# A change to a kernel

A Trainium2 kernel in raw Bass for eight cores. Each change is traced through the code before it is run; then its result is given, and at the end why.

## The reference

~~~python
import numpy as np
import jax
import jax.numpy as jnp
def _softmax(x, axis=-1):
    return jax.nn.softmax(x, axis=axis)
def _gelu(x):
    return jax.nn.gelu(x, approximate=True)
def _silu(x):
    return jax.nn.silu(x)
def _sigmoid(x):
    return jax.nn.sigmoid(x)
def _layernorm(x, axis=-1, eps=1e-5):
    m = jnp.mean(x, axis=axis, keepdims=True)
    v = jnp.var(x, axis=axis, keepdims=True)
    return (x - m) / jnp.sqrt(v + eps)
def _scatter_add(tgt, idx, src, axis=0):
    return tgt.at[idx].add(src)
def _segment_sum(src, seg, n):
    return jax.ops.segment_sum(src, seg, n)
kernel_name = 'mk_seq_preln_d1_jaxref_1024_0b9fb0'
def setup_inputs(seed: int = 0):
    np.random.seed(seed)
    _w = jnp.asarray
    def _L0_attn_setup():
        import jax, jax.numpy as jnp
        import numpy as np
        D_MODEL = 1024
        NUM_HEADS = 16
        HEAD_DIM = D_MODEL // NUM_HEADS
        BATCH = 4
        SEQ = 2048
        def circulant(x, c, b):
            d = c.shape[0]
            y = jnp.fft.irfft(jnp.fft.rfft(x, axis=-1) * jnp.fft.rfft(c), n=d, axis=-1)
            return y + b
        key = jax.random.key(seed)
        ks = jax.random.split(key, 9)
        scale = 1.0 / np.sqrt(D_MODEL)
        inp = {'x': jax.random.normal(ks[0], (BATCH, SEQ, D_MODEL), dtype=jnp.float32), 'wq_c': jax.random.normal(ks[1], (D_MODEL,), dtype=jnp.float32) * scale, 'wq_b': jnp.zeros((D_MODEL,), dtype=jnp.float32), 'wk_c': jax.random.normal(ks[2], (D_MODEL,), dtype=jnp.float32) * scale, 'wk_b': jnp.zeros((D_MODEL,), dtype=jnp.float32), 'wv_c': jax.random.normal(ks[3], (D_MODEL,), dtype=jnp.float32) * scale, 'wv_b': jnp.zeros((D_MODEL,), dtype=jnp.float32), 'wo_c': jax.random.normal(ks[4], (D_MODEL,), dtype=jnp.float32) * scale, 'wo_b': jnp.zeros((D_MODEL,), dtype=jnp.float32)}
        return inp
    _L0_attn_in = _L0_attn_setup()
    def _L0_ffn_setup():
        import jax, jax.numpy as jnp
        import numpy as np
        B, S, D = (1, 2048, 1024)
        E, K, F = (8, 2, 1408)
        NS = 2
        SCALE = 2.5
        def _swiglu_mlp(x, wg, wu, wd):
            return jax.nn.silu(x @ wg) * (x @ wu) @ wd
        key = jax.random.key(seed)
        ks = jax.random.split(key, 8)
        s = 0.02
        return {'hidden_states': jax.random.normal(ks[0], (B, S, D), jnp.float32), 'gate_w': jax.random.normal(ks[1], (E, D), jnp.float32) * s, 'w_gate': jax.random.normal(ks[2], (E, D, F), jnp.float32) * s, 'w_up': jax.random.normal(ks[3], (E, D, F), jnp.float32) * s, 'w_down': jax.random.normal(ks[4], (E, F, D), jnp.float32) * s, 'sw_gate': jax.random.normal(ks[5], (D, F * NS), jnp.float32) * s, 'sw_up': jax.random.normal(ks[6], (D, F * NS), jnp.float32) * s, 'sw_down': jax.random.normal(ks[7], (F * NS, D), jnp.float32) * s}
    _L0_ffn_in = _L0_ffn_setup()
    _d = {
        "L0_attn_x": _L0_attn_in["x"],
        "L0_attn_wq_c": _L0_attn_in["wq_c"],
        "L0_attn_wq_b": _L0_attn_in["wq_b"],
        "L0_attn_wk_c": _L0_attn_in["wk_c"],
        "L0_attn_wk_b": _L0_attn_in["wk_b"],
        "L0_attn_wv_c": _L0_attn_in["wv_c"],
        "L0_attn_wv_b": _L0_attn_in["wv_b"],
        "L0_attn_wo_c": _L0_attn_in["wo_c"],
        "L0_attn_wo_b": _L0_attn_in["wo_b"],
        "L0_ffn_gate_w": _L0_ffn_in["gate_w"],
        "L0_ffn_w_gate": _L0_ffn_in["w_gate"],
        "L0_ffn_w_up": _L0_ffn_in["w_up"],
        "L0_ffn_w_down": _L0_ffn_in["w_down"],
        "L0_ffn_sw_gate": _L0_ffn_in["sw_gate"],
        "L0_ffn_sw_up": _L0_ffn_in["sw_up"],
        "L0_ffn_sw_down": _L0_ffn_in["sw_down"],
    }
    _x0 = _d["L0_attn_x"]
    _d["L0_attn_x"] = jax.random.normal(jax.random.fold_in(jax.random.key(seed), 1), (4, 4096, 1024), dtype=_x0.dtype)
    del _x0
    return _d
def reference(L0_attn_x, L0_attn_wq_c, L0_attn_wq_b, L0_attn_wk_c, L0_attn_wk_b, L0_attn_wv_c, L0_attn_wv_b, L0_attn_wo_c, L0_attn_wo_b, L0_ffn_gate_w, L0_ffn_w_gate, L0_ffn_w_up, L0_ffn_w_down, L0_ffn_sw_gate, L0_ffn_sw_up, L0_ffn_sw_down):
    def _L0_attn_ref(x, wq_c, wq_b, wk_c, wk_b, wv_c, wv_b, wo_c, wo_b):
        import jax, jax.numpy as jnp
        import numpy as np
        D_MODEL = 1024
        NUM_HEADS = 16
        HEAD_DIM = D_MODEL // NUM_HEADS
        BATCH = 4
        SEQ = 2048
        def circulant(x, c, b):
            d = c.shape[0]
            y = jnp.fft.irfft(jnp.fft.rfft(x, axis=-1) * jnp.fft.rfft(c), n=d, axis=-1)
            return y + b
        bs, seq_len, dm = x.shape
        Q = circulant(x, wq_c, wq_b)
        K = circulant(x, wk_c, wk_b)
        V = circulant(x, wv_c, wv_b)
        Q = Q.reshape(bs, seq_len, NUM_HEADS, HEAD_DIM)
        K = K.reshape(bs, seq_len, NUM_HEADS, HEAD_DIM)
        V = V.reshape(bs, seq_len, NUM_HEADS, HEAD_DIM)
        scale = HEAD_DIM ** (-0.5)
        attn_logits = jnp.einsum('bqhd,bkhd->bhqk', Q, K) * scale
        attn_weights = jax.nn.softmax(attn_logits, axis=-1)
        out_heads = jnp.einsum('bhqk,bkhd->bqhd', attn_weights, V)
        out_merge = out_heads.reshape(bs, seq_len, dm)
        out = circulant(out_merge, wo_c, wo_b)
        return out
    def _L0_ffn_ref(hidden_states, gate_w, w_gate, w_up, w_down, sw_gate, sw_up, sw_down):
        import jax, jax.numpy as jnp
        import numpy as np
        B, S, D = (1, 2048, 1024)
        E, K, F = (8, 2, 1408)
        NS = 2
        SCALE = 2.5
        def _swiglu_mlp(x, wg, wu, wd):
            return jax.nn.silu(x @ wg) * (x @ wu) @ wd
        identity = hidden_states
        x = hidden_states.reshape(-1, hidden_states.shape[-1])
        T = x.shape[0]
        logits = x.astype(jnp.float32) @ gate_w.astype(jnp.float32).T
        scores = jax.nn.softmax(logits, axis=-1)
        topk_w, topk_i = jax.lax.top_k(scores, K)
        topk_w = topk_w / (topk_w.sum(-1, keepdims=True) + 1e-20) * SCALE
        combine = jnp.zeros((T, E), jnp.float32).at[jnp.arange(T)[:, None], topk_i].set(topk_w)
        g = jax.nn.silu(jnp.einsum('td,edf->etf', x, w_gate)) * jnp.einsum('td,edf->etf', x, w_up)
        expert_out = jnp.einsum('etf,efd->etd', g, w_down)
        y = jnp.einsum('te,etd->td', combine, expert_out).astype(x.dtype)
        y = y.reshape(identity.shape)
        return y + _swiglu_mlp(identity, sw_gate, sw_up, sw_down)
    x = L0_attn_x
    x = x + _L0_attn_ref(_layernorm(x, axis=-1), L0_attn_wq_c, L0_attn_wq_b, L0_attn_wk_c, L0_attn_wk_b, L0_attn_wv_c, L0_attn_wv_b, L0_attn_wo_c, L0_attn_wo_b)
    x = x + _L0_ffn_ref(_layernorm(x, axis=-1), L0_ffn_gate_w, L0_ffn_w_gate, L0_ffn_w_up, L0_ffn_w_down, L0_ffn_sw_gate, L0_ffn_sw_up, L0_ffn_sw_down)
    return x
~~~

## The kernel

This version passes the check below. Parts that the changes do not touch are left out, as marked.

~~~python
import numpy as np
import ml_dtypes
from contextlib import ExitStack
import concourse.bass as bass
import concourse.mybir as mybir
from concourse.bass_utils import run_bass_kernel_spmd
F32 = mybir.dt.float32
BF16 = mybir.dt.bfloat16
U32 = mybir.dt.uint32
I32 = mybir.dt.int32
AF = mybir.ActivationFunctionType
ALU = mybir.AluOpType
AX = mybir.AxisListType
SEQ, OWN, D = 4096, 2048, 1024
NDT = 8
NH, HD, NPAIR = 16, 64, 8
NTF, NTO = 32, 16
NCH = 4
E, F, FS = 8, 1408, 2816
NFT, NFS = 11, 22
# ... lines 21 to 23 left out
TS = 256
NSUB = TS // 128
NT = (2 * OWN + E * (TS - 1)) // TS
TPE = OWN // TS
TILE = [i // 2 + (i % 2) * ((NT + 1) // 2) for i in range(NT)]
GU_CUT = [(0, 4), (4, 4), (8, 3)]
DN_CUT = [(0, 6), (6, 5)]
NSTEP = NPAIR * NCH
NUNIT = 32 * NSTEP
# ... lines 33 to 38 stand in the diff
        if g < NCH:
            yield g
        yield 4 + g
        yield from range(12 + 4 * g, 16 + 4 * g)
PROJ = list(proj_order())
def fill_jobs():
    for tt in range(4):
        for half in range(2):
# ... lines 47 to 50 left out
    for tt in range(4):
# ... lines 52 to 64 left out
        for pr in range(2):
# ... lines 66 to 70 left out
def fill_value(cc, kind, a=0, b=0):
    return NFILL * cc + FILL_NO[kind, a, b] + 1
def slot_value(cc, kind, a=0, b=0):
    return NPJ + fill_value(cc, kind, a, b)
def paced(costs, units, first, last):
    upto, m, spent, total = [], 0, 0, sum(costs)
# ... lines 77 to 101 left out
    for kind, _, _, k, _ in FILL:
        if kind in BANKED and at < FILL_UPTO[32 * p + kt]:
# ... lines 104 to 106 left out
def build_program():
# ... lines 108 to 121 left out
    swdn_f = nc.dram_tensor("swdn", [4, 128, NFS * 256], F32, kind="ExternalInput").ap()
    swgu = nc.dram_tensor("swgub", [NFS, 128, 2 * NDT * 128], BF16, kind="Internal").ap()
    swdn = nc.dram_tensor("swdnb", [4, 128, NFS * 256], BF16, kind="Internal").ap()
    kd = nc.dram_tensor("kd", [NPAIR, 128, SEQ], BF16, kind="Internal").ap()
# ... lines 126 to 137 stand in the diff
            return En(nc.semaphore(name))
        consts = En(nc.sbuf_tensor("consts", [128, 8], F32))
        C_EPS = consts[:, 0:1]
# ... lines 141 to 143 left out
        identB = En(nc.sbuf_tensor("identB", [128, 128], BF16))
        before = En(nc.sbuf_tensor("before", [128, 128], BF16))
        onesB = En(nc.sbuf_tensor("onesB", [128, 128], BF16))
# ... lines 147 to 153 left out
        region = En(nc.sbuf_tensor("region", [128, E], F32))
        eidx = En(nc.sbuf_tensor("eidx", [128, E], F32))
        ones8 = En(nc.sbuf_tensor("ones8", [128, E], F32))
        tsk = En(nc.sbuf_tensor("tsk", [128, TPE], F32))
        tidx = En(nc.sbuf_tensor("tidx", [128, NT], F32))
        prow = En(nc.sbuf_tensor("prow", [128, NSUB], F32))
        pint = En(nc.sbuf_tensor("pint", [128, 1], I32))
        sel = [En(nc.sbuf_tensor(f"sel{k}", [128, NTO, E], F32)) for k in range(2)]
# ... lines 162 to 168 stand in the diff
        rka = En(nc.sbuf_tensor("rka", [128, NTO, E], F32))
        rkb = En(nc.sbuf_tensor("rkb", [128, NTO, E], F32))
        rm = [En(nc.sbuf_tensor(f"rm{k}", [128, NTO], F32)) for k in range(4)]
        ez = lg
        mask = En(nc.sbuf_tensor("mask", [128, NTO, E], BF16))
# ... lines 174 to 179 stand in the diff
        lnv = En(nc.sbuf_tensor("lnv", [128, NTO], F32))
        rs2 = En(nc.sbuf_tensor("rs2", [128, NTO], F32))
        nm2 = En(nc.sbuf_tensor("nm2", [128, NTO], F32))
        spot = (nc.sbuf_base + 63) // 64 * 64
        def place(name, shape, dt):
            nonlocal spot
            t = nc.alloc_sbuf_tensor_at(name, shape, dt, offset=spot)
            size = 4 if dt == F32 else 2
            for n in shape[1:]:
                size *= n
            spot += size
            return t
# ... lines 192 to 199 left out
        core_end = spot
        xnT = place("xnT", [128, NDT, SEQ], BF16)
        cqp = [place(f"cqp{i}", [128, NDT, 128], BF16) for i in range(2)]
        ckp = [place(f"ckp{i}", [128, NDT, 128], BF16) for i in range(2)]
        cvp = [place(f"cvp{i}", [128, NDT, 128], BF16) for i in range(2)]
        xst_at = spot
        xst = place("xst", [128, 12, D], F32)
# ... lines 207 to 217 stand in the diff
        sprod = place("sprod", [128, NFS, 512], BF16)
        gth = place("gth", [128, 2, 512], BF16)
        ghs = place("ghs", [128, 2, 512], BF16)
        sst_at = spot
        sst = [place(f"sst{i}", [128, 2, 256], F32) for i in range(4)]
        x1c_at = spot
        x1c = place("x1c", [128, 4, D], F32)
        shared_end = spot
        assert spot <= 229344, spot
        egu, edn = [[], []], [[], []]
        spot = core_at
# ... lines 229 to 233 left out
        spot = core_end
        for k, (f0, n) in enumerate(GU_CUT):
            egu[1].append(place(f"egu1{k}", [128, 2, NDT, n * 128], BF16))
        for k, (f0, n) in enumerate(DN_CUT):
            edn[1].append(place(f"edn1{k}", [128, n, D], BF16))
        xeT = [place(f"xeT{i}", [128, NDT, TS], BF16) for i in range(2)]
# ... lines 240 to 252 stand in the diff
        psPb = [psP[i][:].bitcast(BF16) for i in range(2)]
        psOv = psO[:].rearrange("p (h x) -> p h x", x=512)[:, :, 0:260].rearrange(
            "p h (q e) -> p h q e", e=65)
        psT = [psS[i // 2][:, 512 * (i % 2):512 * (i % 2) + 512].bitcast(BF16) for i in range(4)]
        psGU = [psS[i // 2][:, 512 * (i % 2):512 * (i % 2) + 512] for i in range(4)]
        psD = [psO[:, 512 * i:512 * i + 512] for i in range(2)]
        set_up = sem("set_up")
        bias_in, gw_in = sem("bias_in"), sem("gw_in")
        xa_in = [sem(f"xa_in{i}") for i in range(3)]
        var1, rs1_ok, nm1_ok, norm1, tr1 = sem("var1"), sem("rs1_ok"), sem("nm1_ok"), sem("norm1"), sem("tr1")
        xnt_v, xnt_s = sem("xnt_v"), sem("xnt_s")
        v_ones, zero_ok = sem("v_ones"), sem("zero_ok")
        wq_in = [sem(f"wq_in{i}") for i in range(2)]
        wk_in = [sem(f"wk_in{i}") for i in range(2)]
        wv_in = [sem(f"wv_in{i}") for i in range(2)]
        proj, fill, slot_ev = sem("proj"), sem("fill"), sem("slot_ev")
        turned, turn_ev = sem("turned"), sem("turn_ev")
        qk, ex, pv = sem("qk"), sem("ex"), sem("pv")
        o_inv, o_rows = sem("o_inv"), sem("o_rows")
        kv_st = [sem(f"kv_st{i}") for i in range(2)]
        kv_in = [sem(f"kv_in{i}") for i in range(2)]
        sh_cast = sem("sh_cast")
        co_in, bo_in, x_in, bo_add = sem("co_in"), sem("bo_in"), sem("x_in"), sem("bo_add")
# ... lines 276 to 288 stand in the diff
        xtr, xe_ev = sem("xtr"), sem("xe_ev")
# ... lines 290 to 299 stand in the diff
        @blk.gpsimd
        def _(e):
            e.memset(consts[:, 0:1], EPS)
# ... lines 303 to 330 left out
            for i in range(E):
                e.memset(rev8[:, i:i + 1], float(E - i))
                e.memset(region[:, i:i + 1], float(OWN * i))
                e.memset(eidx[:, i:i + 1], float(i))
            for i in range(TPE):
# ... lines 336 to 341 stand in the diff
            e.memset(zero[:], 0.0).then_inc(zero_ok, 1)
            for p in range(2, NPAIR):
                load_pair(p)
# ... lines 345 to 350 left out
            def add_bo(cc):
                e.wait_ge(x_in, 16 * (cc + 1))
                for tt in range(4):
# ... lines 354 to 359 stand in the diff
                    for k in range(2):
                        e.indirect_dma_start(
                            out=xs, out_offset=bass.IndirectOffsetOnAxis(ap=pos_i[:, 4 * cc + tt, k:k + 1], axis=0),
                            in_=xn2r[:, tt, :], in_offset=None).then_inc(sc_st, 16)
            e.wait_ge(bo_in, 16)
            add_bo(0)
            for cc in range(LAST):
                scatter(cc)
                add_bo(cc + 1)
                for q in range(4):
                    for pr in range(2):
                        k = 2 * q + pr
# ... lines 372 to 378 stand in the diff
                f0, n = GU_CUT[k]
                if i >= 2:
                    e.wait_ge(u_mm, NFT * (i - 2) + f0 + n)
                e.indirect_dma_start(
                    out=egu[i % 2][k][:].rearrange("p a t f -> p (a t f)"), out_offset=None, in_=wgu[k],
                    in_offset=bass.IndirectOffsetOnAxis(ap=widx[:, i:i + 1], axis=0),
                    bounds_check=last_row, oob_is_err=False).then_inc(egu_in[i % 2][k], 16)
            def load_expert_dn(i, k):
                if i >= 2:
                    e.wait_ge(down, 2 * NSUB * (i - 1))
                e.indirect_dma_start(
                    out=edn[i % 2][k][:].rearrange("p f d -> p (f d)"), out_offset=None, in_=wdn[k],
                    in_offset=bass.IndirectOffsetOnAxis(ap=widx[:, i:i + 1], axis=0),
                    bounds_check=last_row, oob_is_err=False).then_inc(edn_in[i % 2][k], 16)
            def load_tokens(i):
                for s in range(NSUB):
# ... lines 395 to 403 stand in the diff
            e.wait_ge(fill, fill_value(LAST, "out", 3, 1))
            for k in range(len(GU_CUT)):
                load_expert_gu(0, k)
# ... lines 407 to 409 left out
            e.wait_ge(tab_ok, 2)
            e.wait_ge(sc_st, 16 * 8 * NCH)
            e.wait_ge(slot_ev, slot_value(LAST, "up", NFS - 1))
            for i in range(4):
                e.wait_ge(sst_st[i], 16 * 2 * LAST)
# ... lines 415 to 419 left out
            e.wait_ge(fill, fill_value(LAST, "down", 2, 1))
            load_expert_dn(1, 1)
            e.wait_ge(acc_st, 16 * NCH)
            load_tokens(2)
            load_tokens(3)
            for i in range(2, NT):
                if 4 <= i + 2 < NT:
# ... lines 427 to 447 stand in the diff
                if g >= 3:
                    e.wait_ge(norm1, 4 * (g - 2))
                e.dma_start(out=xst[:, (4 * g) % 12:(4 * g) % 12 + 4, :],
                            in_=xr[4 * g:4 * g + 4].rearrange("t p d -> p t d")).then_inc(xa_in[g % 3], 16)
            for p in range(NPAIR):
# ... lines 453 to 458 left out
                for k in range(2 * p, 2 * p + 2):
                    e.dma_start(out=xs[1024 * k:1024 * (k + 1)].rearrange("(p r) d -> p (r d)", p=128),
                                in_=zero[:]).then_inc(xs_zero, 16)
# ... lines 462 to 470 left out
            def load_x(cc):
                e.dma_start(out=x1c[:], in_=xr[4 * cc:4 * cc + 4].rearrange("t p d -> p t d")).then_inc(x_in, 16)
# ... lines 473 to 478 left out
            def load_swd(cc, q):
                k = 4 * cc + q
                if k >= 2:
                    e.wait_ge(fill, fill_value((k - 2) // 4, "down", (k - 2) % 4, 1))
# ... lines 483 to 485 left out
                    load_swg(cc, f)
                for q in range(2):
                    load_swd(cc, q)
# ... lines 489 to 495 stand in the diff
                    load_x(cc + 1)
                if kind == "up" and a + NSWG < NFS:
                    load_swg(cc, a + NSWG)
# ... lines 499 to 505 left out
            e.wait_ge(xs_zero, 16 * NZERO)
# ... lines 507 to 513 left out
                    for kind, a, b, _, _ in FILL_ENDS[32 * (n % NPAIR) + kt]:
                        after_job(cc, kind, a, b)
            first_loads(LAST)
# ... lines 517 to 542 stand in the diff
            begun = 0
            def take_bank():
                nonlocal begun
# ... lines 546 to 553 left out
            def project(p, m):
# ... lines 555 to 565 left out
                if j < 4:
                    ins = e.matmul(pj[:], cqp[b][:, dt, :], xnT[:, dt, j * 512:(j + 1) * 512],
                                   start=(dt == 0), stop=(dt == NDT - 1))
                elif j < 12:
                    kc = j - 4
                    ins = e.matmul(pj[:], ckp[b][:, dt, :], xnT[:, dt, kc * 512:(kc + 1) * 512],
                                   start=(dt == 0), stop=(dt == NDT - 1))
                else:
                    kt = j - 12
                    ins = e.matmul(pj[:, 0:128], xnT[:, dt, kt * 128:(kt + 1) * 128], cvp[b][:, dt, :],
                                   start=(dt == 0), stop=(dt == NDT - 1))
                if dt == NDT - 1:
                    ins.then_inc(proj, 1)
# ... lines 579 to 587 left out
            for g in range(NG):
                for t in range(4 * g, 4 * g + 4):
# ... lines 590 to 592 left out
                    for dt in range(NDT):
                        ins = e.transpose(psT[t % 4][:, dt * 128:(dt + 1) * 128],
                                          xnst[:, t % 4, dt * 128:(dt + 1) * 128], identB[:])
                    ins.then_inc(tr1, 1)
# ... lines 597 to 599 left out
            def values(u):
# ... lines 601 to 604 left out
                for h in range(2):
                    for qb in range(4):
                        ins = e.matmul(psO[:, 512 * h + 65 * qb:512 * h + 65 * qb + 65],
# ... lines 608 to 610 left out
                ins.then_inc(pv, 1)
            def turn_rows(n):
# ... lines 613 to 615 left out
                for qb in range(4):
                    ins = e.transpose(psPb[b][:, 128 * qb:128 * qb + 128], orow[:, n % 2, qb, :], identB[:])
                ins.then_inc(turned, 1)
                free_at[b] = (turn_ev, n + 1)
            def fill_step(cc, i, k):
# ... lines 621 to 646 left out
                if kind == "out":
                    q0 = a * 128
                    ins = e.matmul(ps[:], outT[cc % 2][:, k, q0:q0 + 128], co_sb[:, k, b * 512:(b + 1) * 512],
                                   start=(k == 0), stop=(k == 7))
                elif kind == "turn":
                    ins = e.transpose(psPb[bank][:, k * 128:(k + 1) * 128], xn2r[:, a, k * 128:(k + 1) * 128],
                                      identB[:])
                elif kind == "logit":
                    tt, dt = k // 8, k % 8
                    ins = e.matmul(ps[:, tt * 8:tt * 8 + 8], xn2T[:, dt, tt * 128:(tt + 1) * 128],
                                   gw_sb[:, dt, :], start=(dt == 0), stop=(dt == NDT - 1))
                elif kind == "rank":
                    tt = k // 2
                    T = 4 * cc + tt
                    if k == 8:
                        ins = e.matmul(ps[:, 32:40], onesB[:], cum[:, T, :], start=True, stop=True)
                    elif k % 2 == 0:
                        ins = e.matmul(ps[:, tt * 8:tt * 8 + 8], before[:], mask[:, T, :], start=True, stop=False)
                    else:
                        ins = e.matmul(ps[:, tt * 8:tt * 8 + 8], onesB[:], cum[:, T, :], start=False, stop=True)
                elif kind in ("gate", "up"):
                    ins = e.matmul(ps[:], swg[(NFS * cc + a) % NSWG][:, 1 if kind == "up" else 0, k, :], xn2T[:, k, :],
                                   start=(k == 0), stop=(k == 7))
                else:
                    tt, f = k // NFS, k % NFS
# ... lines 672 to 674 left out
                    ins = e.matmul(ps[:, tt * 256:tt * 256 + 256], sprod[:, f, q0:q0 + 128],
# ... lines 676 to 829 left out
        def _(e):
            nstep = 0
            def step(ins):
                nonlocal nstep
                nstep += 1
                ins.then_inc(vstep, 1)
                e.wait_ge(vstep, nstep)
            def wide(ap, like):
                return bass.broadcast_tensor_aps(like, ap)[1]
# ... lines 839 to 871 left out
            for g in range(NG):
                e.wait_ge(xa_in[g % 3], 16 * (g // 3 + 1))
                for t in range(4 * g, 4 * g + 4):
                    for half in range(2):
                        ins = e.bn_stats(st6[:, t % 4, 6 * half:6 * half + 6],
# ... lines 877 to 881 left out
                e.scalar_tensor_tensor(nm1[:, Ts], mv1[:, Ts, 0], -1.0, rs1[:, Ts], ALU.mult,
                                       ALU.mult).then_inc(nm1_ok, 1)
# ... lines 884 to 890 left out
            def normalise(n):
# ... lines 892 to 898 left out
                e.tensor_tensor(orow[:, n % 2].rearrange("p q (h d) -> p h q d", d=64), o, r,
                                ALU.mult).then_inc(o_rows, 1)
            def columns_out(n, bank):
# ... lines 902 to 905 left out
                e.tensor_scalar(outT[c % 2][:, p, :], psPb[bank][:, 0:512],
                                biasT[:, 2 * NDT + p:2 * NDT + p + 1], None, ALU.add).then_inc(turn_ev, 1)
            def route_choose(cc, ps):
# ... lines 909 to 930 left out
                T = 4 * cc + 3
                e.tensor_tensor(cum[:, T + 1, :], cum[:, T, :], mask[:, T, :], ALU.add).then_inc(mask_ok, 1)
                e.tensor_tensor(ez[:, Ts, :], lg[:, Ts, :], per(rm[0]), ALU.subtract).then_inc(logit_ok, 1)
                e.tensor_tensor(rm[3][:, Ts], rm[2][:, Ts], rm[0][:, Ts], ALU.subtract).then_inc(logit_ok, 1)
            def route_place(cc, ps):
# ... lines 936 to 939 left out
                e.tensor_tensor(a, wide(region[:].rearrange("p (o e) -> p o e", o=1), a),
                                ps[:, 0:32].rearrange("p (t e) -> p t e", e=E), ALU.add).then_inc(slot_ev, 1)
# ... lines 942 to 946 left out
                e.tensor_copy(pos_i[:, Ts, 1], posf[1][:, Ts]).then_inc(pos_ok, 1)
            def route_weigh(cc):
                Ts = slice(4 * cc, 4 * cc + 4)
                e.wait_ge(exp_ok, 2 * cc + 2)
                step(e.reduce_sum(rm[1][:, Ts], ez[:, Ts, :], axis=AX.X))
                step(e.scalar_tensor_tensor(rm[1][:, Ts], rm[1][:, Ts], 1e-20, rm[3][:, Ts], ALU.mult, ALU.add))
                step(e.tensor_scalar(rm[1][:, Ts], rm[1][:, Ts], 1.0, None, ALU.add))
# ... lines 954 to 963 stand in the diff
                                     wide(tsk[:].rearrange("p (o k) -> p o k", o=1), tk[:]), ALU.is_gt))
                step(e.reduce_sum(ntile[:], tk[:], axis=AX.X))
# ... lines 966 to 971 stand in the diff
                def per_expert(ap):
                    return wide(ap[:].rearrange("p (o e) -> p o e", o=1), a)
                step(e.tensor_tensor(a, per_expert(upto), per_tile(ti[1]), ALU.is_le))
# ... lines 975 to 978 left out
                step(e.tensor_tensor(ti[0][:, 2:NT], ti[2][:, 2:NT], ti[2][:, 0:NT - 2], ALU.is_equal))
                step(e.scalar_tensor_tensor(ti[4][:, 2:NT], ti[0][:, 2:NT], float(E * 128), ti[4][:, 2:NT],
                                            ALU.mult, ALU.add))
# ... lines 982 to 1014 stand in the diff
                Ts = slice(4 * cc, 4 * cc + 4)
                if kind in BANKED:
# ... lines 1017 to 1019 left out
                if kind == "out":
                    e.wait_ge(bo_add, 4 * cc + a + 1)
                    x1 = x1c[:, a, b * 512:(b + 1) * 512]
                    e.tensor_tensor(x1, x1, ps[:], ALU.add).then_inc(slot_ev, 1)
# ... lines 1024 to 1027 left out
                elif kind == "norm":
                    e.wait_ge(rs_ok, 2 * cc + 2)
                    step(e.scalar_tensor_tensor(nm2[:, Ts], mv[:, Ts, 0], -1.0, rs2[:, Ts], ALU.mult, ALU.mult))
                    if cc >= 1:
# ... lines 1032 to 1038 stand in the diff
                                  psb.rearrange("p (dt c2) -> p dt c2", c2=128)).then_inc(slot_ev, 1)
                elif kind == "logit":
                    route_choose(cc, ps)
# ... lines 1042 to 1045 left out
                elif kind == "gate":
                    e.wait_ge(th_ok, NFS * cc + a + 1)
                    e.scalar_tensor_tensor(ghs[:, a % 2, :], gth[:, a % 2, :], 1.0, ps[:], ALU.add,
                                           ALU.mult).then_inc(slot_ev, 1)
                elif kind == "up":
                    e.wait_ge(slot_ev, slot_value(cc, "gate", a))
                    e.scalar_tensor_tensor(sprod[:, a, :], ghs[:, a % 2, :], 0.5, ps[:], ALU.mult,
                                           ALU.mult).then_inc(slot_ev, 1)
                elif kind == "down":
                    k = 2 * a + b
                    if cc == LAST:
                        x1 = x1c[:, 2 * b:2 * b + 2, 256 * a:256 * a + 256]
                        e.tensor_tensor(x1, x1, ps[:].rearrange("p (t d) -> p t d", d=256), ALU.add).then_inc(slot_ev, 1)
                    else:
                        if cc or k >= 4:
                            e.wait_ge(sst_st[k % 4], 16 * (2 * cc + k // 4))
# ... lines 1062 to 1085 left out
            def token_columns(i):
                for s in range(NSUB):
# ... lines 1088 to 1090 left out
                        e.wait_ge(u_mm, NFT * (i - 1))
                    elif m == 0:
                        for k in range(4):
# ... lines 1094 to 1099 stand in the diff
                for f in range(NFT):
                    j = NFT * i + f
                    if f == 0 and i >= 2:
                        e.wait_ge(down, 2 * NSUB * (i - 1))
                    e.wait_ge(g_silu, j + 1)
                    e.wait_ge(u_mm, j + 1)
                    e.tensor_tensor(eprod[b][:, f, :], egs[:, j % 2, :], psGU[(2 * j + 1) % 4][:, 0:TS],
                                    ALU.mult).then_inc(prod_ev, 1)
                if i + 1 < NT:
                    token_columns(i + 1)
                for s in range(NSUB):
                    r = NSUB * i + s
                    if r >= 4:
                        e.wait_ge(y_st[r % 4], 16 * (r // 4))
# ... lines 1114 to 1128 stand in the diff
    idx = (np.arange(D)[None, :] - np.arange(D)[:, None]) % D
    return np.ascontiguousarray(c[idx])
def _biasT(b):
# ... lines 1132 to 1138 left out
def make_inputs(inputs):
# ... lines 1140 to 1142 left out
    base = {
# ... lines 1144 to 1147 left out
        "bT": np.ascontiguousarray(np.concatenate(
            [_biasT(inputs["L0_attn_wq_b"]), _biasT(inputs["L0_attn_wk_b"]),
             _biasT(inputs["L0_attn_wv_b"]), _biasT(inputs["L0_attn_wo_b"])],
            axis=1)),
# ... lines 1152 to 1182 left out
~~~

## The check

Each version is built for the chip and then run in the instruction-level simulator with its race detector on. The run must end, and the outputs must be finite and agree with the reference within bounds. A version can fail by a data race, a semaphore race, a deadlock, NaN or inf, wrong values, a read of memory that it has not written, or a refusal by the build. The simulator fills memory that was never written with NaN and refuses most reads of bytes that still belong to an earlier tile. The race detector takes semaphore waits and drains, with what follows from them, as order. Queue order serves between TensorE's matmuls and transposes, except in the row-tile case below; on another engine it does not order a compute instruction's write after an earlier compute instruction's read, whatever the distance. It also counts as data races, when nothing orders them, two engines on one PSUM bank and 32-partition quadrant, reads included; two matmuls from different row tiles of one tiling mode into one bank and quadrant; and two Pool instructions in which different Q7 cores both read or both write the same 16 partitions, the cores being counted from each operand's start partition. A wait on an engine's compute instruction covers its earlier compute instructions. Most reads of SBUF or PSUM bytes last written under another tensor's name are refused, padding included.

## Change 1, to the kernel above

~~~diff
--- before.py
+++ after.py
@@ -33,6 +33,7 @@
 NPJ = PJOBS * NPAIR
 TURN_AT = 6
 NXG = 8
+DW = D + 32
 NSWG = 5
 def proj_order():
     for g in range(NG):
@@ -126,12 +127,9 @@
     vd = nc.dram_tensor("vd", [NPAIR, 128, 32 * 130], BF16, kind="Internal").ap()
     qd = nc.dram_tensor("qd", [NPAIR, 128, OWN], BF16, kind="Internal").ap()
     out = nc.dram_tensor("out", [OWN, D], F32, kind="ExternalOutput").ap()
-    accd = nc.dram_tensor("accd", [NCH, 4, 128, D], F32, kind="Internal").ap()
-    xs = nc.dram_tensor("xs", [E * OWN, D], BF16, kind="Internal").ap()
-    yd = nc.dram_tensor("yd", [NT * TS, D], F32, kind="Internal").ap()
+    xs = nc.dram_tensor("xs", [E * OWN, DW], BF16, kind="Internal").ap()
     xr = xf.rearrange("(t p) d -> t p d", p=128)
     outr = out.rearrange("(t p) d -> t p d", p=128)
-    ydr = yd.rearrange("(t p) d -> t p d", p=128)
     with ExitStack() as ctx:
         En = ctx.enter_context
         def sem(name):
@@ -162,7 +160,7 @@
         posf = [En(nc.sbuf_tensor(f"posf{k}", [128, NTO], F32)) for k in range(2)]
         wtok = [En(nc.sbuf_tensor(f"wtok{k}", [128, NTO], F32)) for k in range(2)]
         pos_i = En(nc.sbuf_tensor("pos_i", [128, NTO, 2], U32))
-        ypos_i = En(nc.sbuf_tensor("ypos_i", [128, NTO, 2], U32))
+        tokf = En(nc.sbuf_tensor("tokf", [128, NTO], F32))
         widx = En(nc.sbuf_tensor("widx", [128, NT], U32))
         xidx = En(nc.sbuf_tensor("xidx", [128, NT, NSUB], U32))
         lg = En(nc.sbuf_tensor("lg", [128, NTO, E], F32))
@@ -174,6 +172,12 @@
         cum = En(nc.sbuf_tensor("cum", [128, NTO + 1, E], BF16))
         te = [En(nc.sbuf_tensor(f"te{k}", [128, E], F32)) for k in range(4)]
         tk = En(nc.sbuf_tensor("tk", [128, E, TPE], F32))
+        again = En(nc.sbuf_tensor("again", [128, NT], F32))
+        onehot = En(nc.sbuf_tensor("onehot", [128, NT, E], F32))
+        padf = En(nc.sbuf_tensor("padf", [128, NT, NSUB], F32))
+        wrow8 = En(nc.sbuf_tensor("wrow8", [128, 3 * E], F32))
+        wrow = En(nc.sbuf_tensor("wrow", [128, 4], F32))
+        oidx = En(nc.sbuf_tensor("oidx", [128, NXG], U32))
         ti = [En(nc.sbuf_tensor(f"ti{k}", [128, NT], F32)) for k in range(5)]
         st6 = En(nc.sbuf_tensor("st6", [128, 4, 12], F32))
         mv = En(nc.sbuf_tensor("mv", [128, NTO, 2], F32))
@@ -207,11 +211,11 @@
         xnst = place("xnst", [128, 4, D], BF16)
         assert spot <= 229344, spot
         spot = xst_at
-        zero = place("zero", [128, 8 * D], BF16)
+        zero = place("zero", [128, 8 * DW], BF16)
         spot = core_end
         co_sb = place("co_sb", [128, NDT, D], BF16)
         bo_sb = place("bo_sb", [128, D], F32)
-        xn2r = place("xn2r", [128, 4, D], BF16)
+        xn2r = place("xn2r", [128, 4, DW], BF16)
         xn2T = place("xn2T", [128, NDT, 512], BF16)
         swg = [place(f"swg{i}", [128, 2, NDT, 128], BF16) for i in range(NSWG)]
         swd = [place(f"swd{i}", [128, NFS, 256], BF16) for i in range(2)]
@@ -240,13 +244,8 @@
         eprod = [place(f"eprod{i}", [128, NFT, TS], BF16) for i in range(2)]
         egs = place("egs", [128, 2, TS], BF16)
         yst = [place(f"yst{i}", [128, D], F32) for i in range(4)]
-        xg = [place(f"xg{s}", [128, D], BF16) for s in range(NXG)]
-        assert spot - (NXG - 4) * 2 * D <= x1c_at and spot <= shared_end, (spot, x1c_at)
-        assert (NT - 2) % 2 == 1
-        spot = core_end
-        acc = [place(f"acc{i}", [128, D], F32) for i in range(4)]
-        yk = [[place(f"yk{i}{k}", [128, D], F32) for k in range(2)] for i in range(4)]
-        assert spot <= core_end + 67584
+        xg = [place(f"xg{s}", [128, DW], BF16) for s in range(NXG)]
+        assert spot - (NXG - 4) * 2 * DW <= x1c_at and spot <= shared_end, (spot, x1c_at)
         psS = [En(nc.psum_tensor(f"psS{i}", [128, 1024], F32)) for i in range(2)]
         psO = En(nc.psum_tensor("psO", [128, 1024], F32))
         psP = [En(nc.psum_tensor(f"psP{i}", [128, 512], F32)) for i in range(2)]
@@ -276,13 +275,13 @@
         vstep = sem("vstep")
         var_ok, rs_ok, norm2 = sem("var_ok"), sem("rs_ok"), sem("norm2")
         logit_ok, exp_ok, mask_ok = sem("logit_ok"), sem("exp_ok"), sem("mask_ok")
-        pos_ok, sc_st, xs_zero = sem("pos_ok"), sem("sc_st"), sem("xs_zero")
+        pos_ok, w_ok, sc_st, xs_zero = sem("pos_ok"), sem("w_ok"), sem("sc_st"), sem("xs_zero")
         swg_in = [sem(f"swg_in{i}") for i in range(NSWG)]
         swd_in = [sem(f"swd_in{i}") for i in range(2)]
         th_ok = sem("th_ok")
         acc_st = sem("acc_st")
         sst_st = [sem(f"sst_st{i}") for i in range(4)]
-        tab_ok, ypos_ok = sem("tab_ok"), sem("ypos_ok")
+        tab_ok, row_ok = sem("tab_ok"), sem("row_ok")
         egu_in = [[sem(f"egu_in{b}{k}") for k in range(len(GU_CUT))] for b in range(2)]
         edn_in = [[sem(f"edn_in{b}{k}") for k in range(len(DN_CUT))] for b in range(2)]
         xg_in = [sem(f"xg_in{s}") for s in range(NXG)]
@@ -290,10 +289,6 @@
         g_mm, u_mm, g_silu, prod_ev = sem("g_mm"), sem("u_mm"), sem("g_silu"), sem("prod_ev")
         down, y_ev = sem("down"), sem("y_ev")
         y_st = [sem(f"y_st{i}") for i in range(4)]
-        acc_in = [sem(f"acc_in{i}") for i in range(4)]
-        yk_in = [[sem(f"yk_in{i}{k}") for k in range(2)] for i in range(4)]
-        o_add = sem("o_add")
-        o_st = [sem(f"o_st{i}") for i in range(4)]
         NZERO = E * OWN // 1024
         LAST = NCH - 1
         blk = En(nc.Block())
@@ -336,6 +331,8 @@
                 e.memset(tsk[:, i:i + 1], float(TS * i))
             for i in range(NT):
                 e.memset(tidx[:, i:i + 1], float(TILE[i]))
+            for T in range(NTO):
+                e.memset(tokf[:, T:T + 1], float(128 * T))
             e.iota(pint[:], pattern=[[0, 1]], base=0, channel_multiplier=1).then_inc(set_up, 1)
             e.dma_start(out=gw_sb[:], in_=gwT.rearrange("(t p) e -> p t e", p=128)).then_inc(gw_in, 16)
             e.wait_ge(norm1, NTF)
@@ -354,6 +351,7 @@
                     e.tensor_tensor(x1c[:, tt, :], x1c[:, tt, :], bo_sb[:], ALU.add).then_inc(bo_add, 1)
             def scatter(cc):
                 e.wait_ge(pos_ok, cc + 1)
+                e.wait_ge(w_ok, 2 * cc + 2)
                 if cc == 0:
                     e.wait_ge(xs_zero, 16 * NZERO)
                 for tt in range(4):
@@ -372,7 +370,7 @@
                         e.wait_ge(slot_ev, slot_value(cc, "down", q, pr))
                         if k == 0:
                             e.wait_ge(acc_st, 16 * (cc + 1))
-                        e.dma_start(out=accd[cc, 2 * pr:2 * pr + 2, :, 256 * q:256 * q + 256].rearrange("t p d -> p t d"),
+                        e.dma_start(out=outr[4 * cc + 2 * pr:4 * cc + 2 * pr + 2, :, 256 * q:256 * q + 256].rearrange("t p d -> p t d"),
                                     in_=sst[k % 4][:], accum_op=ALU.add).then_inc(sst_st[k % 4], 16)
             last_row = e.to_reg(E * 128 - 1)
             def load_expert_gu(i, k):
@@ -395,9 +393,25 @@
                     m = NSUB * i + s
                     if m >= NXG:
                         e.wait_ge(xtr, m - NXG + 1)
+                        e.wait_ge(row_ok, m - NXG + 1)
                     e.indirect_dma_start(
                         out=xg[m % NXG][:], out_offset=None, in_=xs,
                         in_offset=bass.IndirectOffsetOnAxis(ap=xidx[:, i, s:s + 1], axis=0)).then_inc(xg_in[m % NXG], 16)
+            last_token = e.to_reg(OWN - 1)
+            def add_rows(i):
+                if i == 0:
+                    e.wait_ge(acc_st, 16 * NCH)
+                    for k in range(4):
+                        e.wait_ge(sst_st[k], 16 * 2 * LAST)
+                else:
+                    for r in range(NSUB * (i - 1), NSUB * i):
+                        e.wait_ge(y_st[r % 4], 16 * (r // 4 + 1))
+                for r in range(NSUB * i, NSUB * (i + 1)):
+                    e.wait_ge(y_ev, 2 * (r + 1))
+                    e.indirect_dma_start(
+                        out=out, out_offset=bass.IndirectOffsetOnAxis(ap=oidx[:, r % NXG:r % NXG + 1], axis=0),
+                        in_=yst[r % 4][:], in_offset=None, bounds_check=last_token, oob_is_err=False,
+                        compute_op=ALU.add).then_inc(y_st[r % 4], 16)
             scatter(LAST)
             e.wait_ge(tab_ok, 1)
             e.wait_ge(pv, NUNIT)
@@ -427,21 +441,13 @@
                     load_tokens(i + 2)
                 for k in range(len(GU_CUT)):
                     load_expert_gu(i, k)
+                add_rows(i - 2)
                 for k in range(len(DN_CUT)):
                     load_expert_dn(i, k)
-            e.wait_ge(ypos_ok, 1)
-            e.wait_ge(down, 2 * NSUB * (NT - 1))
+            add_rows(NT - 2)
+            add_rows(NT - 1)
             for i in range(4):
                 e.wait_ge(y_st[i], 16 * ((NT * NSUB + 3 - i) // 4))
-            for T in range(NTO):
-                if T >= 4:
-                    e.wait_ge(o_add, T - 3)
-                for k in range(2):
-                    e.indirect_dma_start(
-                        out=yk[T % 4][k][:], out_offset=None, in_=yd,
-                        in_offset=bass.IndirectOffsetOnAxis(ap=ypos_i[:, T, k:k + 1], axis=0)).then_inc(yk_in[T % 4][k], 16)
-            for i in range(4):
-                e.wait_ge(o_st[i], 16 * (NTO // 4))
         @blk.sync
         def _(e):
             for g in range(NG):
@@ -489,7 +495,7 @@
             def after_job(cc, kind, a, b):
                 if kind == "rows" and cc < LAST:
                     e.wait_ge(slot_ev, slot_value(cc, "out", 3, 1))
-                    e.dma_start(out=accd[cc].rearrange("t p d -> p t d"), in_=x1c[:]).then_inc(acc_st, 16)
+                    e.dma_start(out=outr[4 * cc:4 * cc + 4].rearrange("t p d -> p t d"), in_=x1c[:]).then_inc(acc_st, 16)
                 if kind == "wts" and cc < LAST:
                     e.wait_ge(norm2, 4 * (cc + 1))
                     e.wait_ge(acc_st, 16 * (cc + 1))
@@ -517,26 +523,8 @@
             for kind, a, b, _, _ in FILL:
                 after_job(LAST, kind, a, b)
             e.wait_ge(slot_ev, slot_value(LAST, "down", 3, 1))
-            e.dma_start(out=accd[LAST].rearrange("t p d -> p t d"), in_=x1c[:]).then_inc(acc_st, 16)
-            for m in range(NT * NSUB):
-                e.wait_ge(y_ev, 2 * (m + 1))
-                e.dma_start(out=ydr[NSUB * TILE[m // NSUB] + m % NSUB], in_=yst[m % 4][:]).then_inc(y_st[m % 4], 16)
-            def load_acc(T):
-                e.dma_start(out=acc[T % 4][:], in_=accd[T // 4, T % 4]).then_inc(acc_in[T % 4], 16)
-            e.wait_ge(down, 2 * NSUB * (NT - 1))
+            e.dma_start(out=outr[4 * LAST:4 * LAST + 4].rearrange("t p d -> p t d"), in_=x1c[:]).then_inc(acc_st, 16)
             e.wait_ge(acc_st, 16 * NCH)
-            for i in range(4):
-                e.wait_ge(sst_st[i], 16 * 2 * LAST)
-            for T in range(4):
-                load_acc(T)
-            for T in range(NTO):
-                e.wait_ge(o_add, T + 1)
-                e.dma_start(out=outr[T], in_=acc[T % 4][:]).then_inc(o_st[T % 4], 16)
-                if T + 4 < NTO:
-                    e.wait_ge(o_st[T % 4], 16 * (T // 4 + 1))
-                    load_acc(T + 4)
-            for i in range(4):
-                e.wait_ge(o_st[i], 16 * (NTO // 4))
         @blk.tensor
         def _(e):
             free_at = [None, None]
@@ -954,10 +942,25 @@
                 step(e.reciprocal(rm[1][:, Ts], rm[1][:, Ts]))
                 step(e.tensor_scalar(wtok[0][:, Ts], rm[1][:, Ts], 2.5, None, ALU.mult))
                 step(e.tensor_tensor(wtok[1][:, Ts], rm[3][:, Ts], wtok[0][:, Ts], ALU.mult))
+                a, b = rka[:, Ts, :], rkb[:, Ts, :]
+                for k, ap in enumerate((a, b)):
+                    step(e.tensor_tensor(ap, sel[k][:, Ts, :],
+                                         wide(wtok[k][:, Ts].rearrange("p (t o) -> p t o", o=1), a), ALU.mult))
+                if cc == 0:
+                    step(e.tensor_copy(prow[:, 0:1], pint[:]))
+                step(e.tensor_tensor(a, a, b, ALU.add))
+                for k in range(3):
+                    part = xn2r[:, :, D + E * k:D + E * k + E]
+                    step(e.tensor_copy(part, a))
+                    if k < 2:
+                        step(e.tensor_tensor(a, a, part, ALU.subtract))
+                like = xn2r[:, :, D + 24:D + 28]
+                e.tensor_copy(like, wide(tokf[:, Ts].rearrange("p (t o) -> p t o", o=1), like)).then_inc(w_ok, 1)
+                e.tensor_copy(xn2r[:, :, D + 28:DW],
+                              wide(prow[:, 0:1].rearrange("p (t o) -> p t o", o=1), like)).then_inc(w_ok, 1)
             def tile_table():
-                cnt, ntile, upto, t0 = te[0], te[1], te[2], te[3]
+                cnt, ntile, upto = te[0], te[1], te[2]
                 a, b = (bo_sb[:, k * NT * E:(k + 1) * NT * E].rearrange("p (i e) -> p i e", e=E) for k in range(2))
-                step(e.tensor_copy(prow[:, 0:1], pint[:]))
                 for s in range(1, NSUB):
                     step(e.tensor_scalar(prow[:, s:s + 1], prow[:, 0:1], float(128 * s), None, ALU.add))
                 step(e.tensor_tensor(tk[:], wide(cnt[:].rearrange("p (e o) -> p e o", o=1), tk[:]),
@@ -966,6 +969,7 @@
                 step(e.tensor_tensor_scan(upto[:], ones8[:], ntile[:], 0.0, ALU.mult, ALU.add))
                 step(e.tensor_scalar(ti[0][:, 0:1], upto[:, 7:8], -1.0, None, ALU.add))
                 step(e.tensor_scalar(ti[1][:], tidx[:], ti[0][:, 0:1], None, ALU.min))
+                step(e.tensor_tensor(again[:], tidx[:], ti[1][:], ALU.is_gt))
                 yield
                 def per_tile(ap):
                     return wide(ap[:].rearrange("p (i o) -> p i o", o=1), a)
@@ -982,33 +986,22 @@
                 e.tensor_copy(widx[:], ti[4][:]).then_inc(tab_ok, 1)
                 yield
                 step(e.tensor_tensor(ti[3][:], ti[1][:], ti[3][:], ALU.subtract))
-                step(e.tensor_tensor(a, per_expert(eidx), per_tile(ti[2]), ALU.is_equal))
-                step(e.tensor_tensor(b, a, per_expert(cnt), ALU.mult))
+                step(e.tensor_tensor(onehot[:], per_expert(eidx), per_tile(ti[2]), ALU.is_equal))
+                step(e.tensor_tensor(b, onehot[:], per_expert(cnt), ALU.mult))
                 e.wait_ge(tab_ok, 1)
                 step(e.reduce_sum(ti[4][:], b, axis=AX.X))
                 step(e.tensor_scalar(ti[4][:], ti[4][:], -1.0, None, ALU.add))
                 step(e.tensor_scalar(ti[3][:], ti[3][:], float(TS), None, ALU.mult))
+                step(e.scalar_tensor_tensor(ti[3][:], again[:], float(OWN), ti[3][:], ALU.mult, ALU.add))
                 yield
                 tis = bo_sb[:, 512:512 + NT * NSUB].rearrange("p (i s) -> p i s", s=NSUB)
                 for s in range(NSUB):
                     step(e.tensor_scalar(tis[:, :, s], ti[3][:], prow[:, s:s + 1], None, ALU.add))
+                    step(e.tensor_tensor(padf[:, :, s], tis[:, :, s], ti[4][:], ALU.is_gt))
                     step(e.tensor_tensor(tis[:, :, s], tis[:, :, s], ti[4][:], ALU.min))
                     step(e.scalar_tensor_tensor(tis[:, :, s], ti[2][:], float(OWN), tis[:, :, s], ALU.mult, ALU.add))
+                step(e.tensor_scalar(padf[:], padf[:], float(OWN), None, ALU.mult))
                 e.tensor_copy(xidx[:], tis).then_inc(tab_ok, 1)
-                yield
-                step(e.tensor_tensor(t0[:], upto[:], ntile[:], ALU.subtract))
-                step(e.tensor_scalar(t0[:], t0[:], float(TS), None, ALU.mult))
-                step(e.tensor_tensor(t0[:], t0[:], region[:], ALU.subtract))
-                yield
-                for k in range(2):
-                    step(e.tensor_tensor(rka[:], sel[k][:], wide(t0[:].rearrange("p (o e) -> p o e", o=1), rka[:]),
-                                         ALU.mult))
-                    step(e.reduce_sum(rm[1][:], rka[:], axis=AX.X))
-                    step(e.tensor_tensor(posf[k][:], posf[k][:], rm[1][:], ALU.add))
-                    ins = e.tensor_copy(ypos_i[:, :, k], posf[k][:])
-                    if k == 1:
-                        ins.then_inc(ypos_ok, 1)
-                    yield
             rest = tile_table()
             def after_job(cc, kind, a, b):
                 nonlocal taken
@@ -1032,7 +1025,7 @@
                         e.wait_ge(sc_st, 16 * 8 * cc)
                     for tt in range(4):
                         T = 4 * cc + tt
-                        e.tensor_scalar(xn2r[:, tt, :], x1c[:, tt, :], rs2[:, T:T + 1], nm2[:, T:T + 1],
+                        e.tensor_scalar(xn2r[:, tt, 0:D], x1c[:, tt, :], rs2[:, T:T + 1], nm2[:, T:T + 1],
                                         ALU.mult, ALU.add).then_inc(norm2, 1)
                 elif kind == "turn":
                     e.tensor_copy(xn2T[:, :, a * 128:(a + 1) * 128],
@@ -1094,6 +1087,13 @@
                             e.wait_ge(sst_st[k], 16 * 2 * LAST)
                     e.tensor_copy(xeT[i % 2][:, :, s * 128:(s + 1) * 128],
                                   psPb[m % 2].rearrange("p (dt c2) -> p dt c2", c2=128)).then_inc(xe_ev, 1)
+                    x = xg[m % NXG]
+                    parts = x[:, D:D + 24].rearrange("p (k e) -> p k e", e=E)
+                    step(e.tensor_tensor(wrow8[:].rearrange("p (k e) -> p k e", e=E), parts,
+                                         wide(onehot[:, i:i + 1, :], parts), ALU.mult))
+                    step(e.reduce_sum(wrow[:, m % 4:m % 4 + 1], wrow8[:], axis=AX.X))
+                    e.scalar_tensor_tensor(oidx[:, m % NXG:m % NXG + 1], x[:, D + 24:D + 25], padf[:, i, s:s + 1],
+                                           x[:, D + 28:D + 29], ALU.add, ALU.add).then_inc(row_ok, 1)
             token_columns(0)
             for i in range(NT):
                 b = i % 2
@@ -1114,15 +1114,8 @@
                     for half in range(2):
                         n = 2 * r + half
                         e.wait_ge(down, n + 1)
-                        e.tensor_copy(yst[r % 4][:, half * 512:(half + 1) * 512], psD[n % 2]).then_inc(y_ev, 1)
-            for T in range(NTO):
-                e.wait_ge(acc_in[T % 4], 16 * (T // 4 + 1))
-                for k in range(2):
-                    e.wait_ge(yk_in[T % 4][k], 16 * (T // 4 + 1))
-                step(e.scalar_tensor_tensor(acc[T % 4][:], yk[T % 4][0][:], wtok[0][:, T:T + 1], acc[T % 4][:],
-                                            ALU.mult, ALU.add))
-                e.scalar_tensor_tensor(acc[T % 4][:], yk[T % 4][1][:], wtok[1][:, T:T + 1], acc[T % 4][:],
-                                       ALU.mult, ALU.add).then_inc(o_add, 1)
+                        e.tensor_scalar(yst[r % 4][:, half * 512:(half + 1) * 512], psD[n % 2],
+                                        wrow[:, r % 4:r % 4 + 1], None, ALU.mult).then_inc(y_ev, 1)
     return nc
 def _circulant(c):
     c = np.asarray(c, np.float32)
~~~

### Trace

1. Diff in order.
 - `DW = D + 32` = 1056. `accd` and `yd` go; `xs` rows become DW wide.
 - `ypos_i` goes; `tokf`, `again`, `onehot`, `padf`, `wrow8`, `wrow`, `oidx` come.
 - `zero`, `xn2r` and `xg` widen; `acc` and `yk` go.
 - Semaphores `w_ok` and `row_ok` come; `ypos_ok`, `acc_in`, `yk_in`, `o_add`, `o_st` go.
 - Pool: `tokf` memsets, a `w_ok` wait in `scatter`, accumulation into `outr`, a `row_ok` wait in `load_tokens`, and `add_rows`.
 - Sync: stores go to `outr`; the final combine goes.
 - Vector: `route_weigh` packs weights and token number into `xn2r`; `tile_table` makes `again`, `onehot`, `padf`; `token_columns` makes `wrow` and `oidx`; `yst` is scaled by `wrow`.

2. Space. NT = (4096+2040)//256 = 23. New tensors: 64+92+736+184+96+16+32 = 1220 B, less 128 for `ypos_i`, so core_end rises by about 1092 B. The largest phase after core_end is 65536+12288+49152+8192 = 135168 B, unchanged. Core sizes are left out, so the total against 229344 cannot be formed; growth is small.

3. Overlaps relative to core_end. `xn2r` grows by 256 B: 20480–28928. Then `swg` is 37120–57600, `swd` to 80128, `sprod` to 102656, `gth` and `ghs` to 106752, `sst` to 114944, `x1c` to 131328. In the expert phase `xeT` starts at 67584, `yst` is 88064–104448, `xg0..3` 104448–112896, and `xg4..7` end at 121344. The assert compares 112896 <= 114944 and 121344 <= 131328: both hold. `xg0..3` end exactly where `sst3` begins, and the four `sst_st` waits come before.
 `edn1[1]` (57344) newly touches the last 256 B of `swg[4]`; its load follows `fill_value(LAST, "down", 2, 1)`, after every "up" matmul. `edn1[0]` (45056) newly touches the end of `swg[1]`; its load line is left out. `slot_value(LAST, "up", NFS - 1)` is waited for nearby. `xg4` lies in `sst3` and `x1c`, after `acc_st, 16 * NCH`.

4. `xs` zeroing. 16 DMAs of 1024 rows viewed as [128, 8·DW] match `zero` [128, 8·DW]. Its 16896 B fit inside the 49152 B of `xst`, after `norm1, NTF`.

5. Is every column of `xn2r` written before `scatter` reads it? `norm` writes 0:1024; the three parts write D..D+24; the last two copies write D+24..28 and D+28..32. `scatter` waits `w_ok` 2cc+2, i.e. the last copy, which covers earlier Vector work. Rewriting for cc+1 follows `e.wait_ge(sc_st, 16 * 8 * cc)` in `norm`. Covered.

6. Packing values. `a` is weight times one-hot; part 0 is the bf16 rounding, and two residues follow, each in a `step`. `tokf` is 128·T with T ≤ 15 and `prow` is 0..127, both exact in bf16. `prow[:, 0:1]` is written at cc == 0, before its use and before `tile_table`. Shapes: [128,4,1] and [128,1,1] broadcast to [128,4,4]. Reuse of `rka` and `rkb` is safe against `route_place`, since `route_weigh` opens with a stepped `reduce_sum` and the last reads of `a` are stepped. `tokf` is memset before the `set_up` increment, and before the `bo_add` increments that the Vector waits for in the "out" job.

7. `tile_table`. For repeated tiles `again` = 1, so `ti[3]` gains 2048 and every row exceeds cnt-1 ≤ 2047: `padf` is 1, then 2048. For partly filled tiles, rows past cnt-1 are padded likewise. The index is clamped afterwards, so `xidx` stays valid. `oidx` = 128T + 2048 + p for padding is at least 2048 > `last_token` = 2047, so dropped under `oob_is_err=False`. Duplicates created by clamping therefore never write. `bo_sb` scratch uses 368 elements plus 512..558, disjoint; `onehot` has its own storage. The driver of `rest` is left out; how it treats the smaller number of yields is unseen.

8. `token_columns`, m = 0, 7, 45. The Vector reads `xg[m % 8]` after evacuating the transpose, so the PE's wait for `xg_in` precedes it, if the left-out `xtr` wait stands where the PSUM read needs it. Reuse of `xg` at m = 8 waits `xtr` 1 and `row_ok` 1; all reads of x finish before or with that increment.

9. `wrow[m % 4]`: can m = 4 (tile 2) overwrite a value still read by `yst` of r = 0? Vector order is products(1), `token_columns(2)`, `yst(1)`; `yst(0)` precedes products(1). Between `yst(0)` and the `reduce_sum` stands a stepped `tensor_tensor`, whose wait covers earlier instructions. So the old read is ordered, and tile 1 uses slots 2 and 3.

10. `oidx[m % 8]`: m = 8 (tile 4) overwrites the offsets of the DMA for r = 0. `token_columns(4)` runs in iteration 3; `yst(2)`, before it, waited `y_st[0]` ≥ 16 for r = 4, which is the DMA r = 0. For m = 9, r = 5 waited for r = 1. In general row m-8 was awaited at r = m-4. The reader `add_rows` waits `y_ev` 2(r+1), later on Vector than the `oidx` write.

11. Accumulation order in `out`. The Trainium skill's DMA page warns that an accumulate reads its destination and writes later, losing another write in between. Base rows: `add_rows(0)` waits `acc_st` 64 and each `sst_st` 96 = 6·16, all six accumulates per slot. Tile i waits both `y_st` counts of tile i-1, hence earlier tiles too. Within one tile, r = 2i and 2i+1 are distinct tokens of one expert, so rows are disjoint. Within a DMA the token indices are unique, as that page requires. Chunk accumulates wait `acc_st` and cover disjoint blocks of `outr`.

12. Semaphore counts. `y_st[0]` gets r = 0,4,…,44: 12 increments, matching (46+3)//4; slot 3 gets 11 = 46//4. Removed waits belonged to `acc`, `yk` and `ydr`, which have gone.

13. Does `add_rows(i - 2)` inside the Pool loop block itself? At i = 2 it waits `y_ev` 4: tile 0 with weights loaded and tokens 0–3 loaded. `token_columns(1)` before `yst(0)` needs only those. At i = 12, `yst(10)` needs `y_st` of tile 8, issued at i = 10; tokens 11 were issued at i = 9. `load_expert_dn(12)` wants `down` 44, tile 10, already implied by `y_ev`. The tail runs tiles 21 and 22. No cycle.

14. `scatter` now waits for `route_weigh`, which itself waits `exp_ok`. The sync side ties "wts" to `load_x(cc + 1)`, and `add_bo(cc + 1)` comes after `scatter(cc)`, so nothing printed makes weighing depend on it.

15. Operands. DMA accumulation is issued by Pool, fp32 to fp32. `padf` and `wrow` are [128,1] fp32 scalars. `psD` is the only PSUM input of the scaled write, to SBUF.

16. Forecast: the riskiest access is the read-add-write of `out`, closed by `y_st[r % 4], 16 * (r // 4 + 1)` in `add_rows`; offset reuse closes at exactly the needed count. Remaining risk lies in unprinted lines. A pass is expected.

Verdict before the run: it passes the check (chance of passing: 80 in 100).

### Result

The version passed the check. It also gave the right result on a Trainium2 chip.

## Why change 1 passed

A near version produced NaN or inf:

~~~text
NonfiniteError: xn2r_66 has 1 nan elements, 0.0007398200757575758%
~~~

From that version to this one (the hunks that bear on the fault; 3 others are left out):

~~~diff
--- before.py
+++ after.py
@@ -217,6 +217,4 @@
         bo_sb = place("bo_sb", [128, D], F32)
         xn2r = place("xn2r", [128, 4, DW], BF16)
-        row_w = xn2r[:, :, D:D + 16].bitcast(F32)
-        row_t = xn2r[:, :, D + 16:DW].bitcast(F32)
         xn2T = place("xn2T", [128, NDT, 512], BF16)
         swg = [place(f"swg{i}", [128, 2, NDT, 128], BF16) for i in range(NSWG)]
@@ -949,8 +949,14 @@
                 if cc == 0:
                     step(e.tensor_copy(prow[:, 0:1], pint[:]))
-                    for T in range(NTO):
-                        step(e.tensor_scalar(tokf[:, T:T + 1], prow[:, 0:1], float(128 * T), None, ALU.add))
-                step(e.tensor_tensor(row_w, a, b, ALU.add))
-                e.tensor_copy(row_t, wide(tokf[:, Ts].rearrange("p (t o) -> p t o", o=1), a)).then_inc(w_ok, 1)
+                step(e.tensor_tensor(a, a, b, ALU.add))
+                for k in range(3):
+                    part = xn2r[:, :, D + E * k:D + E * k + E]
+                    step(e.tensor_copy(part, a))
+                    if k < 2:
+                        step(e.tensor_tensor(a, a, part, ALU.subtract))
+                like = xn2r[:, :, D + 24:D + 28]
+                e.tensor_copy(like, wide(tokf[:, Ts].rearrange("p (t o) -> p t o", o=1), like)).then_inc(w_ok, 1)
+                e.tensor_copy(xn2r[:, :, D + 28:DW],
+                              wide(prow[:, 0:1].rearrange("p (t o) -> p t o", o=1), like)).then_inc(w_ok, 1)
             def tile_table():
                 cnt, ntile, upto = te[0], te[1], te[2]
@@ -1083,8 +1089,10 @@
                                   psPb[m % 2].rearrange("p (dt c2) -> p dt c2", c2=128)).then_inc(xe_ev, 1)
                     x = xg[m % NXG]
-                    step(e.tensor_tensor(wrow8[:], x[:, D:D + 16].bitcast(F32), onehot[:, i, :], ALU.mult))
+                    parts = x[:, D:D + 24].rearrange("p (k e) -> p k e", e=E)
+                    step(e.tensor_tensor(wrow8[:].rearrange("p (k e) -> p k e", e=E), parts,
+                                         wide(onehot[:, i:i + 1, :], parts), ALU.mult))
                     step(e.reduce_sum(wrow[:, m % 4:m % 4 + 1], wrow8[:], axis=AX.X))
-                    e.tensor_tensor(oidx[:, m % NXG:m % NXG + 1], x[:, D + 16:D + 18].bitcast(F32),
-                                    padf[:, i, s:s + 1], ALU.add).then_inc(row_ok, 1)
+                    e.scalar_tensor_tensor(oidx[:, m % NXG:m % NXG + 1], x[:, D + 24:D + 25], padf[:, i, s:s + 1],
+                                           x[:, D + 28:D + 29], ALU.add, ALU.add).then_inc(row_ok, 1)
             token_columns(0)
             for i in range(NT):
~~~

The riskiest place is what the extra 32 bf16 columns of `xn2r` hold, since `scatter` sends each row to `xs` as bf16.

The near version wrote fp32 through `row_w = xn2r[:, :, D:D + 16].bitcast(F32)` and `row_t`, so one fp32 value filled two bf16 elements. The low half of an fp32 weight is arbitrary mantissa bits; if its eight bf16 exponent bits are all ones and its fraction is not zero, it reads as NaN. The message fits: 1 / (128 · 1056) = 1 / 135168, or 0.00073982 %, one element of one `xn2r[:, tt, :]` slice. A weight half is likely: integer tokens up to 2047 leave the low half's exponent bits mostly zero. The message names no instruction; `scatter`'s read is the likely one.

The passing version stores real bf16 numbers: `step(e.tensor_copy(part, a))` three times, subtracting each part from `a` after the first two, and the token as 128·T plus p, both exact. `token_columns` multiplies the three parts by the one-hot row and sums them, and adds the two token parts. The rule, from the message, is that the checker tests data that is read as bf16, as `scatter` reads `xn2r`, as bf16 numbers. The near version on a chip was not run.

The trace in hindsight. Step 6 decided it: three bf16 parts, and "128·T with T ≤ 15 and `prow` is 0..127, both exact in bf16", so every packed column is a finite bf16 number. Step 5 showed all 32 columns written before `scatter` reads them. The trace did not consider fp32 bits lying in a bf16 tensor, which this version does not have. Steps 9 to 11 closed the slot reuse and the accumulation into `out`; recounted, `sst_st` 96, `acc_st` 64 and `y_st` 12 and 11 hold. Step 2 (space total), part of step 3 (`edn1[0]`), step 6 (most of `route_place`), step 7 (the driver of `rest`) and step 8 (`xtr`) rested on left-out lines; the pass settles those doubts for the checker.

To carry over. When a change packs fp32 values into spare columns of a bf16 tensor, check whether each half is a finite bf16 number wherever the tensor is read as bf16; rounded parts with residues stay finite.
